# A change to a kernel

A Trainium2 kernel in raw Bass. Each change is traced through the code before it is run; then its result is given, and at the end why.

## The inputs

From the reference program:

~~~python
kernel_name = 'mk_adaln_d2_jaxref_r8_fe24c0'
~~~

The reference program's inputs, by name, type and shape:

~~~text
L0_attn_x: float32 [4, 1024, 128]
L0_attn_W_attn: float32 [128, 384]
L0_attn_b_attn: float32 [384]
L0_attn_W_proj: float32 [128, 128]
L0_attn_b_proj: float32 [128]
L0_ffn_gate_w: float32 [8, 128]
L0_ffn_experts_gate_up: float32 [8, 352, 128]
L0_ffn_experts_down: float32 [8, 128, 176]
L0_ffn_shared_gate_w: float32 [352, 128]
L0_ffn_shared_up_w: float32 [352, 128]
L0_ffn_shared_down_w: float32 [128, 352]
L0_ffn_shared_expert_gate_w: float32 [1, 128]
L0_c: float32 [4, 128]
L0_wmod: float32 [128, 768]
L1_attn_in_W: float32 [128, 128]
L1_attn_in_b: float32 [128]
L1_attn_log_dt: float32 [128]
L1_attn_C: float32 [128, 32, 2]
L1_attn_log_A_real: float32 [128, 32]
L1_attn_A_imag: float32 [128, 32]
L1_attn_D_skip: float32 [128]
L1_attn_glu_W: float32 [256, 128]
L1_attn_glu_b: float32 [256]
L1_attn_out_W: float32 [128, 128]
L1_attn_out_b: float32 [128]
L1_ffn_Wg: float32 [8, 128]
L1_ffn_W1: float32 [8, 352, 128]
L1_ffn_W2: float32 [8, 352, 128]
L1_ffn_W3: float32 [8, 128, 352]
L1_c: float32 [4, 128]
L1_wmod: float32 [128, 768]
~~~

## The kernel

This version passes the check below. Parts that the changes do not touch are left out, as marked.

~~~python
from contextlib import ExitStack
import numpy as np
import concourse.bass as bass
from concourse import mybir
F32 = mybir.dt.float32
BF16 = mybir.dt.bfloat16
U32 = mybir.dt.uint32
ALU = mybir.AluOpType
ACT = mybir.ActivationFunctionType
AX = mybir.AxisListType
P = 128
NB, T, C = 4, 1024, 128
TOK = NB * T
NT = TOK // P
TPB = T // P
ST = 512
NH, HD = 16, 8
HQ = 4
# ... lines 19 to 21 left out
KR = TERMS * HD
# ... lines 23 to 31 left out
def semaphore_of(nc, phase, name):
    s = phase.enter_context(nc.semaphore(name))
    phase.callback(nc.sync.sem_clear, s)
    return s
def after(eng, sem, n):
    if not (isinstance(n, int) and n <= 0):
        eng.wait_ge(sem, n)
# ... lines 39 to 47 left out
class Work:
    pass
class Chain:
    def __init__(self, eng, sem, base=0):
        self.eng, self.sem, self.base, self.n = eng, sem, base, 0
    def __call__(self, ins):
        self.n += 1
        ins.then_inc(self.sem, 1)
        self.eng.wait_ge(self.sem, self.base + self.n)
def batch_statistics(nc, link, w, b):
    v, st, s = nc.vector, w.bnst, slice(b * TPB, (b + 1) * TPB)
    for t in range(b * TPB, (b + 1) * TPB):
        ins = v.bn_stats(st[:, t, :], w.x[:, t, :])
    link(ins)
    v.tensor_tensor(w.mean[:, s], st[:, s, 1], st[:, s, 4], ALU.add)
    v.tensor_tensor(w.t0[:, s], st[:, s, 1], st[:, s, 4], ALU.subtract)
    link(v.tensor_tensor(w.t1[:, s], st[:, s, 2], st[:, s, 5], ALU.add))
    v.tensor_scalar(w.mean[:, s], w.mean[:, s], 0.5, None, ALU.mult)
    v.tensor_tensor(w.t0[:, s], w.t0[:, s], w.t0[:, s], ALU.mult)
    link(v.tensor_scalar(w.t1[:, s], w.t1[:, s], 1.0 / C, EPS, ALU.mult, ALU.add))
    return v.scalar_tensor_tensor(out=w.t1[:, s], in0=w.t0[:, s], scalar=0.25, in1=w.t1[:, s], op0=ALU.mult, op1=ALU.add)
def front_phase(nc, w, d, m):
    with ExitStack() as ctx:
        sb = lambda n, s, t=F32: ctx.enter_context(nc.sbuf_tensor(n, s, t))
        ps = lambda n, s, t=F32: ctx.enter_context(nc.psum_tensor(n, s, t))
        sem = lambda n: semaphore_of(nc, ctx, n)
        NS = 2 * NB
# ... lines 75 to 98 left out
        st_step, var_done, root_done, shifted = sem("st_step"), sem("var_done"), sem("root_done"), sem("shifted")
# ... lines 100 to 104 left out
        with nc.Block() as block:
            @block.sync
            def _(sp):
# ... lines 108 to 126 left out
                sp.dma_start(w.bv[:], d.b_attn[2 * C:].rearrange("(o c) -> o c", o=1).to_broadcast([P, C])).then_inc(bv_in, 16)
# ... lines 128 to 134 left out
                sp.dma_start(w.bo[:], d.b_proj.rearrange("(o c) -> o c", o=1).to_broadcast([P, C])).then_inc(cst_in, 16)
# ... lines 136 to 174 left out
            def _(dve):
# ... lines 176 to 178 left out
                def statistics(b):
                    dve.wait_ge(x_in[b], 16)
                    batch_statistics(nc, link, w, b).then_inc(var_done, 1)
                def shifts(b):
                    dve.wait_ge(root_done, b + 1)
                    t = tiles_of(b)
                    link(v.reciprocal(w.rstd[:, t], w.t1[:, t]))
                    v.scalar_tensor_tensor(out=shift[:, t], in0=w.mean[:, t], scalar=-1.0, in1=w.rstd[:, t], op0=ALU.mult,
                                           op1=ALU.mult).then_inc(shifted, 1)
# ... lines 188 to 268 left out
            def _(act):
                def root(b):
                    act.wait_ge(var_done, b + 1)
                    of_batch = w.t1[:, b * TPB:(b + 1) * TPB]
                    nc.scalar.activation(of_batch, of_batch, ACT.Sqrt).then_inc(root_done, 1)
# ... lines 274 to 392 left out
OPENING = [0, 3]
# ... lines 394 to 396 left out
PBUF = [0, 1, 2, 3, 0, 1, 2, 0, 1, 3]
# ... lines 398 to 405 left out
NTI = len(TITEMS)
LAST = [max(m for m, units in enumerate(TITEMS) if any(c == cc for cc, u in units)) for c in range(NCH)]
# ... lines 408 to 412 left out
NS = len(SITEMS)
# ... lines 414 to 417 left out
def _ring():
    before = [("s", 0, n) for n in range(NS)] + [("s", 1, 0), ("s", 1, 1), (MAXT, 0, 0), ("s", 1, 2)]
    out = {(t, m): [] for t in range(NQUAD + 1) for m in range(NTI)}
    for t in range(1, NQUAD):
        for n in range(3 if t == 1 else 0, NS):
            at = place_of(t, n)
            out[at // NTI, at % NTI].append(("s", t, n))
        at = place_of(t, NS - 1) + 3
# ... lines 426 to 437 left out
PAIR = 2 * T
# ... lines 439 to 445 left out
def load_quad(sp, w, d, t):
    b, quad, buf = t // NQ, t % NQ, w.qk[t % 4]
    row = 0
    for n, rows in enumerate((3, 2, 1)):
        for side, term, step in ((0, n, 0), (1, 0, C * T)):
            for s in range(2):
                at = b * (3 * C * T) + quad * (HD * HQ * T) + (side * NB * 3 + term) * (C * T) + s * PAIR
# ... lines 453 to 456 left out
def attention_phase(nc, w, d):
    with ExitStack() as ctx:
        sb = lambda n, s, t=F32: ctx.enter_context(nc.sbuf_tensor(n, s, t))
        ps = lambda n, s, t=F32: ctx.enter_context(nc.psum_tensor(n, s, t))
        sem = lambda n: semaphore_of(nc, ctx, n)
# ... lines 462 to 496 left out
        with nc.Block() as block:
            @block.gpsimd
            def _(pool):
# ... lines 500 to 511 left out
                def residual(b):
                    if b == 0:
                        pool.wait_ge(gate_in, 16)
                    nc.gpsimd.tensor_tensor(gated_bias[:, b], w.gate[:, 0, b], w.bo[:], ALU.mult).then_inc(bias_gated, 1)
# ... lines 516 to 533 left out
            def _(sp):
                def max_to_rows(t):
                    sp.wait_ge(s_free, MAX_AT[t])
                    for s in range(2):
                        for r in range(2):
                            at = 64 * s + KR + r
# ... lines 540 to 560 left out
            def _(pe):
# ... lines 562 to 636 left out
                def after_item(t, m):
                    for c in range(NCH):
                        at = NTI * t + m - LAST[c] - (4 if c in OPENING else 3)
# ... lines 640 to 652 left out
            def _(act):
# ... lines 654 to 656 left out
                for t in range(NQUAD):
                    for m, units in enumerate(TITEMS):
# ... lines 659 to 664 left out
                        at = PBUF[c] * HQ + u
# ... lines 666 to 715 left out
def project_phase(nc, w, d):
    with ExitStack() as ctx:
        sb = lambda n, s, t=F32: ctx.enter_context(nc.sbuf_tensor(n, s, t))
        ps = lambda n, s, t=F32: ctx.enter_context(nc.psum_tensor(n, s, t))
        sem = lambda n: semaphore_of(nc, ctx, n)
# ... lines 721 to 724 left out
        po = ps("po", [P, 2, ST])
        y_in, y_tr, y_T, o_ps, o_step, x_done = sem("y_in"), sem("y_tr"), sem("y_T"), sem("o_ps"), sem("o_step"), sem("x_done")
        with nc.Block() as block:
# ... lines 728 to 737 left out
            def _(pe):
# ... lines 739 to 745 left out
                def project(b, u):
# ... lines 747 to 751 left out
                    ins.then_inc(o_ps, 1)
                staged(pe, 2 * NB, (0, transpose), (1, project))
            @block.vector
            def _(dve):
# ... lines 756 to 760 left out
                def residual(b, u):
                    s = 2 * b + u
                    dve.wait_ge(o_ps, s + 1)
# ... lines 764 to 766 left out
                    xs = w.x[:, bass.ds(b * TPB + u * 4, 4), :]
                    nc.vector.tensor_tensor(xs, xs, o[u][:], ALU.add).then_inc(x_done, 1)
# ... lines 769 to 777 left out
EMPTY = NE * RTILES
XROWS = (EMPTY + NE) * P
# ... lines 780 to 782 left out
def weights_parts(nc, w, d, layer, ctx, banks_of, freed):
# ... lines 784 to 788 left out
    sem = lambda n: semaphore_of(nc, ctx, f"{n}_w{layer}")
# ... lines 790 to 797 left out
    def load(sp, e):
        if e == NE:
            u, srcs, dn_src = WB, (d.sg, d.su), d.sd
        else:
            u, srcs, dn_src = e % WB, [a[e] for a in ups], down[e]
            if e >= WB:
                sp.wait_ge(w_tr, place(e - WB) + 1)
        if layer == 0 and e < NE:
            sp.wait_ge(zeroed, 1)
            sp.dma_start(rows[u][:, 0:2], srcs[0].rearrange("(k r) c -> r k c", k=2)[0:P]).then_inc(w_in[u], 16)
            sp.dma_start(rows[u][0:48, 2], srcs[0][I + P:2 * I]).then_inc(w_in[u], 16)
            sp.dma_start(rows[u][64:112, 2], srcs[0][P:I]).then_inc(w_in[u], 16)
        else:
            for k, src in enumerate(srcs):
                sp.dma_start(rows[u][:, k], src.rearrange("(n p) c -> p n c", p=R)).then_inc(w_in[u], 16)
        sp.dma_start(dn[u][:, 0:dn_src.shape[1]], dn_src).then_inc(w_in[u], 16)
# ... lines 814 to 841 left out
        ins = nc.scalar.copy(dst[0:cs[0], 0:len(full), :], bank[0:cs[0], 0:len(full) * C].rearrange("p (m c) -> p m c", c=C))
# ... lines 843 to 845 left out
    def clear(pool):
# ... lines 847 to 851 left out
def route_parts(nc, w, d, layer, ctx, bank):
    NR = NE + 1 if layer == 0 else NE
# ... lines 854 to 867 left out
    sem = lambda n: semaphore_of(nc, ctx, f"{n}_{layer}")
# ... lines 869 to 892 left out
    r_in, r_tr, r_step = sem("r_in"), sem("r_tr"), sem("r_step")
    var_done, root_done, h_done, tr_done, hT_done, h_kept = (sem("var_done"), sem("root_done"), sem("h_done"),
# ... lines 895 to 941 left out
    def tail(sp, e):
        if e == 0:
            sp.wait_ge(tails_set, 1)
        at = sp.value_load(w.tail[0:1, e:e + 1], min_val=0, max_val=XROWS - P)
        sp.dma_start(d.xg[layer][bass.ds(at, P), :], w.empty[:, e]).then_inc(tails_out, 16)
    def gpsimd_part(pool):
        if layer == 0:
            clear_rows(pool)
        for k in range(2):
            nc.gpsimd.iota(w.h[k][:, :, C:C + 1].bitcast(U32), pattern=[[P, NT], [0, 1]], base=k * TOK,
                           channel_multiplier=1).then_inc(ids_set, 1)
        pool.wait_ge(ids_set, 2)
    def scatter(pool, n):
# ... lines 955 to 959 left out
        nc.gpsimd.indirect_dma_start(out=d.xg[layer], out_offset=bass.IndirectOffsetOnAxis(ap=w.slot[:, k, t:t + 1], axis=0),
                                     in_=w.h[k][:, t, :], in_offset=None).then_inc(scattered[b], 16)
    link = Chain(nc.vector, r_step)
    def tables(dve, wave):
# ... lines 964 to 967 left out
        got = count[:, wave]
        if last:
            link(v.tensor_tensor(off[:], got, first_row[:], ALU.add))
            v.tensor_copy(w.tail[:], off[:]).then_inc(tails_set, 1)
            dve.wait_ge(tails_set, 1)
        link(v.tensor_scalar(nt[:], got, 63.5 if last else -63.5, 1.0 / P, ALU.add, ALU.mult))
# ... lines 974 to 982 left out
        link(v.tensor_tensor_scan(out=off[:], data0=w.iota[:, 1:2].to_broadcast([P, NE]), data1=nt[:], initial=0.0,
# ... lines 984 to 986 left out
        link(v.tensor_tensor(ge[:, 0:n], iota.rearrange("p (i o) -> p i o", o=1).to_broadcast([P, n, NE]),
                             off[:].rearrange("p (o e) -> p o e", o=1).to_broadcast([P, n, NE]), ALU.is_ge))
        v.tensor_tensor(jump[:, 0:n], ge[:, 0:n], skip[:].rearrange("p (o e) -> p o e", o=1).to_broadcast([P, n, NE]), ALU.mult)
# ... lines 990 to 995 left out
        link(v.tensor_tensor(digits, digits, w.octal[:].rearrange("p (o j) -> p o j", o=1).to_broadcast([P, n // UN, UN]), ALU.mult))
# ... lines 997 to 1008 left out
    def vector_part(dve):
        v = nc.vector
        weight = lambda k, b: w.h[k][:, tiles_of(b), C + 1:C + 2].rearrange("p t o -> p (t o)")
        def statistics(b):
            batch_statistics(nc, link, w, b).then_inc(var_done, 1)
        def rows(b):
            dve.wait_ge(root_done, b + 1)
            link(v.reciprocal(w.rstd[:, tiles_of(b)], w.t1[:, tiles_of(b)]))
            for u in range(2):
# ... lines 1018 to 1023 left out
                link(v.tensor_tensor(h, h, w.modr[:, 2 * layer + 1, b:b + 1, :].to_broadcast([P, 4, C]), ALU.mult))
                v.tensor_tensor(h, h, w.modr[:, 2 * layer, b:b + 1, :].to_broadcast([P, 4, C]), ALU.add).then_inc(h_done, 1)
        def experts_of(b):
# ... lines 1027 to 1033 left out
            if layer == 0:
                v.tensor_tensor(ex[:, s, :], top[:, s, :], top[:, s, 0:1].to_broadcast([P, TPB, 8]), ALU.subtract).then_inc(sub_done, 1)
# ... lines 1036 to 1039 left out
            eb = w.iota[:, 0:NE].rearrange("p (e o) -> p e o", o=1).to_broadcast([P, NE, TPB])
            for k in range(2):
                of_k = idf[:, s, k:k + 1].rearrange("p t o -> p o t").to_broadcast([P, NE, TPB])
# ... lines 1043 to 1051 left out
        def places(b):
# ... lines 1053 to 1064 left out
            ins = v.tensor_tensor(row[:], rank_ps.rearrange("p (e t) -> p e t", e=NE),
                                  first_row[:].rearrange("p (e o) -> p e o", o=1).to_broadcast([P, NE, TPB]), ALU.add)
# ... lines 1067 to 1087 left out
        statistics(0)
# ... lines 1089 to 1091 left out
        statistics(1)
# ... lines 1093 to 1095 left out
        for b in range(NB):
# ... lines 1097 to 1102 left out
            if b + 1 < NB:
                if b + 2 < NB:
                    statistics(b + 2)
# ... lines 1106 to 1113 left out
    def scalar_part(act):
        def root(b):
            act.wait_ge(var_done, b + 1)
            nc.scalar.activation(w.t1[:, tiles_of(b)], w.t1[:, tiles_of(b)], ACT.Sqrt).then_inc(root_done, 1)
# ... lines 1118 to 1138 left out
        def shared_out(s):
            act.wait_ge(d_ps, M * (s + 1))
            for j in range(4):
                t = 4 * s + j
                ins = nc.scalar.activation(w.sh[:, t, :], pd[:, s % 2, j * C:(j + 1) * C], ACT.Copy, scale=w.shw[:, t:t + 1])
# ... lines 1144 to 1170 left out
    def tensor_part(pe):
# ... lines 1172 to 1178 left out
        def logits(s):
# ... lines 1180 to 1182 left out
            for j in range(4):
                at = (4 * u + j) * NR
                ins = nc.tensor.matmul(logits_ps[:, at:at + NR], hT[:, s % HB, j * C:(j + 1) * C], w.rt[:], start=True, stop=True)
# ... lines 1186 to 1243 left out
    made = Work()
    made.sync, made.gpsimd, made.vector, made.scalar, made.tensor = sync_part, gpsimd_part, vector_part, scalar_part, tensor_part
    made.scatter, made.tables, made.tail, made.tails_out = scatter, tables, tail, tails_out
    made.tables_set, made.ranked, made.w_read, made.w_copied, made.sh_out = tables_set, ranked, w_read, w_copied, sh_out
    return made
def experts_parts(nc, w, d, layer, ctx, bank, routed):
# ... lines 1250 to 1255 left out
    sem = lambda n: semaphore_of(nc, ctx, f"{n}_{layer}")
# ... lines 1257 to 1266 left out
    yo = [sb(f"yo{u}", [P, C]) for u in range(UN)]
    place = sb("place", [P, UN], U32)
    pT, pd = [bank[:, 0, 0:P], bank[:, 6, 0:P]], [bank[:, 1, 0:C], bank[:, 7, 0:C]]
# ... lines 1270 to 1276 stand in the diff
        words, reached = {}, []
        def expert(n):
            if n in first_of and n not in reached:
# ... lines 1280 to 1285 left out
    def sync_part(sp):
        rows = d.xg[layer].rearrange("(i p) c -> i p c", p=P)
        for n in range(NSLOT):
# ... lines 1289 to 1299 left out
            at = sp.value_load(w.tile_row[0:1, n:n + 1], min_val=0, max_val=EMPTY + NE - 1)
            sp.dma_start(xt[n % UN][:], rows[bass.ds(at, 1)][0]).then_inc(x_in[n % UN], 16)
            if layer == 1 and waves[0][1] <= n < waves[0][1] + NE:
                routed.tail(sp, n - waves[0][1])
    def clear(pool):
        for u in range(WST):
            ins = pool.memset(hid[u][:, 1, :], 0.0)
        ins.then_inc(hid_set, 1)
    def scatter(pool, n):
        u = n % UN
        pool.wait_ge(y_done, n + 1)
        nc.gpsimd.indirect_dma_start(out=d.yk, out_offset=bass.IndirectOffsetOnAxis(ap=place[:, u:u + 1], axis=0),
                                     in_=yo[u][:], in_offset=None).then_inc(y_out[u], 16)
    def scalar_part(act):
# ... lines 1314 to 1318 left out
        def lay_up(n):
            after(act, up_ps, n - WST + 1)
            e = expert(n)
            nc.scalar.copy(up_at[n % WST][:, M * P:M * P + 352], w.up[:, bass.ds(e, 1)][:, 0, 1, :]).then_inc(up_laid, 1)
# ... lines 1323 to 1345 left out
    def vector_part(dve):
        expert = expert_reader(dve)
        def lay_gate(n):
            after(dve, up_ps, n - WST + 1)
            e = expert(n)
            of_e = w.up[:, bass.ds(e, 1)][:, 0, 0, :]
            nc.vector.tensor_copy(up_at[n % WST][:, 0:of_e.shape[-1]], of_e).then_inc(gate_laid, 1)
# ... lines 1353 to 1364 left out
        def gated(b):
            of_batch = w.sh[:, b * TPB:(b + 1) * TPB, :]
            nc.vector.tensor_tensor(of_batch, of_batch, w.gate[:, 1, b:b + 1, :].to_broadcast([P, TPB, C]), ALU.mult).then_inc(sh_gated, 1)
# ... lines 1368 to 1374 stand in the diff
        else:
            for u in range(WST):
                for k in range(2):
                    ins = nc.vector.memset(up_at[u][:, k * M * P + 352:(k + 1) * M * P], 0.0)
            ins.then_inc(pads_set, 1)
# ... lines 1380 to 1391 left out
    def tensor_part(pe):
# ... lines 1393 to 1397 left out
        def up(n):
            pe.wait_ge(in_T, n + 1)
            pe.wait_ge(gate_laid, n + 1)
# ... lines 1401 to 1405 left out
            else:
                pe.wait_ge(up_laid, n + 1)
# ... lines 1408 to 1412 left out
        def down(n):
# ... lines 1414 to 1416 left out
            wt = w.down[:, bass.ds(e, 1)][:, 0]
# ... lines 1418 to 1425 left out
        else:
            pe.wait_ge(pads_set, 1)
        for n in range(-2, NSLOT + 1):
# ... lines 1429 to 1431 left out
                up(n + 1)
            if 0 <= n - 1 < NSLOT:
# ... lines 1434 to 1440 stand in the diff
    gat = [[w.h[k][:].rearrange("p t c -> p (t c)")[:, u * ST:(u + 1) * ST].rearrange("p (j c) -> p j c", j=4) for u in range(4)]
           for k in range(2)]
    got = [sem(f"got{u}") for u in range(4)]
    c_step, x_done, stored = sem("c_step"), sem("x_done"), sem("x_stored")
    def sync_part(sp):
        for s in range(2 * NB):
            u = s % 4
            after(sp, x_done, s - 3)
            for k in range(2):
                at = k * TOK + s * ST
                sp.dma_start(gat[k][u], d.yk[at:at + ST, :].rearrange("(j p) c -> p j c", p=P)).then_inc(got[u], 16)
    def vector_part(dve):
        v = nc.vector
        link = Chain(dve, c_step)
        for s in range(2 * NB):
            u, b = s % 4, s // 2
            dve.wait_ge(got[u], 16 * 2 * (s // 4 + 1))
            a0, a1 = gat[0][u], gat[1][u]
            link(v.tensor_tensor(a0, a0, a1, ALU.add))
            link(v.tensor_tensor(a0, a0, w.gate[:, 3, b:b + 1, :].to_broadcast([P, 4, C]), ALU.mult))
            v.tensor_tensor(w.x[:, 4 * s:4 * s + 4, :], w.x[:, 4 * s:4 * s + 4, :], a0, ALU.add).then_inc(x_done, 1)
    def scalar_part(act):
        xo = d.out.rearrange("b (n p) c -> p (b n) c", p=P)
        for s in range(2 * NB):
            act.wait_ge(x_done, s + 1)
            act.dma_start(xo[:, 4 * s:4 * s + 4, :], w.x[:, 4 * s:4 * s + 4, :]).then_inc(stored, 16)
        act.wait_ge(stored, 16 * 2 * NB)
# ... lines 1468 to 1473 stand in the diff
        routed = route_parts(nc, w, d, layer, ctx, bank)
        experts = experts_parts(nc, w, d, layer, ctx, bank, routed)
        if layer == 1:
            combined = combine_parts(nc, w, d, ctx)
        with nc.Block() as block:
            @block.sync
            def _(sp):
                routed.sync(sp)
# ... lines 1482 to 1488 stand in the diff
                if layer == 0:
                    experts.clear(pool)
                routed.gpsimd(pool)
                ahead = 2 * NT if layer == 0 else ROWS_AHEAD
                for n in range(ahead):
                    routed.scatter(pool, n)
                for n in range(NSLOT):
                    experts.scatter(pool, n)
                    if ahead + n < 2 * NT:
                        routed.scatter(pool, ahead + n)
            @block.vector
# ... lines 1500 to 1506 stand in the diff
                routed.scalar(act)
                experts.scalar(act)
# ... lines 1509 to 1511 left out
            def _(pe):
                routed.tensor(pe)
                experts.tensor(pe)
# ... lines 1515 to 1522 left out
def s4_phase(nc, w, d, m):
    m.u_all = w.v[:].rearrange("p a b c -> p (a b c)").rearrange("p (c t) -> p c t", t=NT)
    m.h_keep = w.sh
    s4_core(nc, w, d, m)
    s4_gate(nc, w, d, m)
def s4_parameter_parts(nc, w, d, m, ctx, pm, px, spare):
    glub, inb, outb, dskip, cols = m.glub, m.inb, m.outb, m.dskip, m.cols
    sb = lambda n, s, t=F32: ctx.enter_context(nc.sbuf_tensor(n, s, t))
    sem = lambda n: semaphore_of(nc, ctx, n)
# ... lines 1532 to 1541 left out
    gflat, rflat, aflat = (x[:].rearrange("p k b c -> p (k b c)") for x in (w.gate, w.modr, w.moda))
# ... lines 1543 to 1563 left out
    def loads(sp):
# ... lines 1565 to 1574 left out
        sp.dma_start(inb[:], d.in_b.rearrange("(o c) -> o c", o=1).to_broadcast([P, C])).then_inc(s_in, 16)
        sp.dma_start(outb[:], d.out_b.rearrange("(o c) -> o c", o=1).to_broadcast([P, C])).then_inc(s_in, 16)
# ... lines 1577 to 1590 left out
    def rates(pool):
# ... lines 1592 to 1596 left out
        nc.gpsimd.tensor_copy(drows.rearrange("g (c n) -> g c n", c=CG),
                              drow.rearrange("g (c o) -> g c o", o=1).to_broadcast([NG, CG, NSTATE])).then_inc(rates_set, 1)
    def gpsimd(pool):
        g = nc.gpsimd
        link = Chain(pool, p_step)
        by_l = w.iota[:, 0:LW].rearrange("p (o l) -> p o l", o=1).to_broadcast([P, GI, LW])
        pool.wait_ge(zeroed, 1)
        pool.wait_ge(c_step, 2)
        for n in range(NI):
# ... lines 1606 to 1609 left out
            link(g.tensor_tensor(ph, by_l, cols[:, PH_, gs].rearrange("p (g o) -> p g o", o=1).to_broadcast([P, GI, LW]), ALU.mult))
            link(g.tensor_scalar(mag[n], ph, ROUND, ROUND, ALU.add, ALU.subtract))
            g.tensor_tensor(ph, ph, mag[n], ALU.subtract).then_inc(phase_done, 1)
        for n in range(NI):
# ... lines 1614 to 1622 left out
            for a, k in enumerate((CR_, CI_)):
                ins = g.tensor_tensor(cdiag[n % 2][:, :, a, 0:CG], cols[:, k, gs].rearrange("p (g o) -> p g o", o=1).to_broadcast([P, GI, CG]),
                                      own[:, a, :].rearrange("p (o c) -> p o c", o=1).to_broadcast([P, GI, CG]), ALU.mult)
# ... lines 1626 to 1700 left out
    link = Chain(nc.vector, c_step)
# ... lines 1702 to 1710 left out
        link(v.scalar_tensor_tensor(out=cols[:, R_, :], in0=ea[:], scalar=-1.0, in1=edt[:], op0=ALU.mult, op1=ALU.mult))
        link(v.scalar_tensor_tensor(out=cols[:, PH_, :], in0=edt[:], scalar=1.0 / (2.0 * np.pi), in1=raw[:, 0, :], op0=ALU.mult, op1=ALU.mult))
# ... lines 1713 to 1719 left out
    def coefficients(dve):
        v = nc.vector
        dve.wait_ge(e_done, 5)
        v.tensor_tensor(zz[:, 0:2, :], zz[:, 0:2, :], ex[:, 0:1, :].to_broadcast([P, 2, NG]), ALU.mult)
# ... lines 1724 to 1744 left out
    made = Work()
    made.loads, made.coefficient_loads, made.rates, made.gpsimd = loads, coefficient_loads, rates, gpsimd
    made.stored_behind, made.powers_kept, made.kernel_kept = stored_behind, powers_kept, kernel_kept
    made.coefficient_columns, made.weights, made.tensor, made.scalar = coefficient_columns, weights, tensor, scalar
    made.exponentials, made.phases, made.coefficients = exponentials, phases, coefficients
    return made
def s4_core(nc, w, d, m):
    cols, inT, inb, u_all, h = m.cols, m.inT, m.inb, m.u_all, m.h_keep
    NI = NG // GI
    CI = GI * CG
    with ExitStack() as ctx:
        sb = lambda n, s, t=F32: ctx.enter_context(nc.sbuf_tensor(n, s, t))
        sem = lambda n: semaphore_of(nc, ctx, n)
# ... lines 1758 to 1760 left out
        h_c = sb("h_c", [P, NG, 2, NT])
        s_all, h_all = sb("s_all", [P, TPB, NG, 2, NB]), sb("h_all", [P, TPB, NG, 2, NB])
        q = sb("hq", [P, 2, NG, 2, NB])
        y_odd, shift = sb("y_odd", [P, ST]), sb("shift4", [P, NT])
        bank = ctx.enter_context(nc.psum_tensor("s4_banks", [P, 8, ST], F32))
        matrix = lambda x, at: x[:, at:at + CI * P].rearrange("p (c l) -> p c l", l=P)
        flat, vflat = arena[:].rearrange("p a x -> p (a x)"), vr[:].rearrange("p n a g l -> p (n a g l)")
# ... lines 1768 to 1782 stand in the diff
        y_st = [sem(f"y_st{u}") for u in range(2)]
        with nc.Block() as block:
            @block.sync
            def _(sp):
# ... lines 1787 to 1807 stand in the diff
                    matrix_in(n)
                for n in (6, 7):
                    sp.wait_ge(t_ps, n - 5)
                    matrix_in(n)
                for n in range(NI):
                    sp.wait_ge(y_out, n + 1)
                    dst = bass.AP(d.yt.tensor, n * (CI * TOK), [[P, P], [CG * TOK, GI], [1, P]])
                    sp.dma_start(dst, yl[n % 2]).then_inc(y_st[n % 2], 16)
                for u in range(2):
                    sp.wait_ge(y_st[u], 16 * (NI // 2))
            @block.vector
# ... lines 1819 to 1834 stand in the diff
                    link(v.reciprocal(w.rstd[:, t], w.t1[:, t]))
                    v.scalar_tensor_tensor(out=shift[:, t], in0=w.mean[:, t], scalar=-1.0, in1=w.rstd[:, t], op0=ALU.mult,
                                           op1=ALU.mult).then_inc(shifted, 1)
                def rows(b):
                    dve.wait_ge(norm_done, b + 1)
                    for s in (2 * b, 2 * b + 1):
                        hs = h[:, 4 * s:4 * s + 4, :]
                        link(v.tensor_tensor(hs, hs, w.moda[:, 1, b:b + 1, :].to_broadcast([P, 4, C]), ALU.mult))
                        v.tensor_tensor(hs, hs, w.moda[:, 0, b:b + 1, :].to_broadcast([P, 4, C]), ALU.add).then_inc(h_done, 1)
                def inputs_out(s):
                    dve.wait_ge(u_ps, s + 1)
                    dst = u_all.rearrange("p c t -> p t c")[:, 4 * s:4 * s + 4, :]
                    v.tensor_tensor(dst, bank[:, 2 + s % 2, :].rearrange("p (j c) -> p j c", j=4),
                                    inb[:].rearrange("p (o c) -> p o c", o=1).to_broadcast([P, 4, C]), ALU.add).then_inc(u_out, 1)
                def states_out(n):
                    dve.wait_ge(s_ps, n + 1)
# ... lines 1851 to 1866 stand in the diff
                    rows(b)
                    if 0 < b < NB - 1:
                        inputs_out(2 * b - 2)
                        inputs_out(2 * b - 1)
                inputs_out(2 * NB - 2)
# ... lines 1872 to 1877 stand in the diff
                for t in range(1, TPB):
                    hp = h_all[:, t - 1].rearrange("p g a b -> p g (a b)")
                    for k, a in enumerate((DR_, DI_)):
                        cb = cols[:, a, :].rearrange("p (g o) -> p g o", o=1).to_broadcast([P, NG, 2 * NB])
# ... lines 1882 to 1887 left out
                for k in range(4):
                    gs = slice(k * PIECE, (k + 1) * PIECE)
                    hr, hi = (h_all[:, :, gs, a, :].rearrange("p t g b -> p g b t") for a in range(2))
                    cb = lambda a: cols[:, a, gs].rearrange("p (g o u) -> p g o u", o=1, u=1).to_broadcast([P, PIECE, NB, TPB])
# ... lines 1892 to 1894 left out
                    v.tensor_tensor(by_tile(qc[:, 2, gs]), hr, cb(CI_), ALU.mult)
                    link(v.tensor_tensor(by_tile(qc[:, 3, gs]), hi, cb(CR_), ALU.mult))
# ... lines 1897 to 1909 stand in the diff
                    of_batch = w.t1[:, b * TPB:(b + 1) * TPB]
                    act.wait_ge(var_done, b + 1)
# ... lines 1912 to 1917 stand in the diff
                    ins.then_inc(norm_done, 1)
                def transposed(s):
# ... lines 1920 to 1944 left out
            def _(pe):
# ... lines 1946 to 1958 left out
                def turn(n):
                    pe.wait_ge(p_in[n // 2], 16)
# ... lines 1961 to 1965 left out
                def states(n):
                    after(pe, s_out, n - 3)
                    for g in range(GI):
                        for a in range(2):
                            at = (2 * g + a) * NT
                            for c in range(CG):
                                r = slice(c * NSTATE, (c + 1) * NSTATE)
                                ins = nc.tensor.matmul(bank[r, n % 4, at:at + NT], vr[:, n, a, g, r], u_all[:, (n * GI + g) * CG + c, :],
                                                       start=True, stop=True, skip_group_check=True, tile_position=(0, c * NSTATE))
                    ins.then_inc(s_ps, 1)
                def local_part(n):
                    pe.wait_ge(tz_in[n], 16)
                    for g in range(GI):
                        for c in range(CG):
                            ins = nc.tensor.matmul(bank[c * NT:(c + 1) * NT, (4 + n) % 8, g * P:(g + 1) * P], u_all[:, n * CI + g * CG + c, :],
                                                   tz[n][:, g * CG + c, :], start=g == 0, stop=False, skip_group_check=True,
                                                   tile_position=(0, c * NT))
# ... lines 1983 to 2012 left out
def s4_gate(nc, w, d, m):
    gluT, glub, outT = m.gluT, m.glub, m.outT
    with ExitStack() as ctx:
        sb = lambda n, s, t=F32: ctx.enter_context(nc.sbuf_tensor(n, s, t))
        ps = lambda n, s, t=F32: ctx.enter_context(nc.psum_tensor(n, s, t))
        sem = lambda n: semaphore_of(nc, ctx, n)
        yT = [sb(f"gyT{u}", [P, ST]) for u in range(2)]
        sig = [sb(f"gsig{u}", [P, ST]) for u in range(2)]
        y2 = [sb(f"gy2{u}", [P, ST]) for u in range(2)]
        o = [sb(f"go{u}", [P, 4, C]) for u in range(2)]
# ... lines 2023 to 2029 stand in the diff
                def load(b, u):
                    s = 2 * b + u
                    after(sp, z_ps, s - 1)
                    sp.dma_start(yT[u][:], d.yt[:, bass.ds(s * ST, ST)]).then_inc(y_in[u], 16)
                staged(sp, 2 * NB, (0, load))
            @block.tensor
            def _(pe):
                def gates(b, u):
                    s = 2 * b + u
                    pe.wait_ge(y_in[u], 16 * b + 16)
                    after(pe, y2_done, s - 1)
                    for k in range(2):
                        ins = nc.tensor.matmul(pz[:, 2 * u + k, :], gluT[:, k, :], yT[u][:], start=True, stop=True)
                    ins.then_inc(z_ps, 1)
# ... lines 2044 to 2050 stand in the diff
                staged(pe, 2 * NB, (0, gates), (1, project))
            @block.scalar
            def _(act):
                def sigmoid(b, u):
                    s = 2 * b + u
                    act.wait_ge(z_ps, s + 1)
                    after(act, y2_done, s - 1)
                    nc.scalar.activation(sig[u][:], pz[:, 2 * u + 1, :], ACT.Sigmoid, bias=glub[:, 1:2]).then_inc(sg_done, 1)
                staged(act, 2 * NB, (0, sigmoid))
            @block.vector
            def _(dve):
                v = nc.vector
                def gated(b, u):
                    s = 2 * b + u
                    dve.wait_ge(sg_done, s + 1)
                    after(dve, o_ps, s - 1)
                    v.scalar_tensor_tensor(out=y2[u][:], in0=pz[:, 2 * u, :], scalar=glub[:, 0:1], in1=sig[u][:],
                                           op0=ALU.add, op1=ALU.mult).then_inc(y2_done, 1)
                def residual(b, u):
# ... lines 2070 to 2077 stand in the diff
def program(nc, d):
    d.qk = nc.dram_tensor("qk", [2, NB, 3, C, T], BF16, kind="Internal").ap()
    d.xg = [nc.dram_tensor(f"xg{layer}", [XROWS, XW], F32, kind="Internal").ap() for layer in range(2)]
    d.yk = nc.dram_tensor("yk", [2 * TOK + 2 * NE * P, C], F32, kind="Internal").ap()
    d.modrows = nc.dram_tensor("modrows", [10, NB, C], F32, kind="Internal").ap()
    d.powers = nc.dram_tensor("powers", [P, 2, NG, LW], F32, kind="Internal").ap()
    d.yt = nc.dram_tensor("yt", [C, TOK], F32, kind="Internal").ap()
    d.kpad = nc.dram_tensor("kpad", [C, 2 * P], F32, kind="Internal").ap()
    w = Work()
    with ExitStack() as ctx:
        sb = lambda n, shape, t=F32: ctx.enter_context(nc.sbuf_tensor(n, shape, t))
        w.x = sb("x", [P, NT, C])
# ... lines 2090 to 2094 left out
        w.bnst = sb("bnst", [P, NT, 6])
        w.mean, w.rstd, w.t0, w.t1 = (sb(n, [P, NT]) for n in ("mean", "rstd", "t0", "t1"))
        w.mod = sb("mod", [P, 2, NB])
        w.gate, w.modr = sb("gate", [P, 4, NB, C]), sb("modr", [P, 4, NB, C])
# ... lines 2099 to 2104 left out
        w.sh = w.y[:].rearrange("p a b c -> p (a b c)").rearrange("p (t c) -> p t c", c=C)
        m = Work()
        m.ident = w.ident
        m.inT, m.gluT, m.outT = sb("inT", [P, C]), sb("gluT", [P, 2, C]), sb("outT", [P, C])
        m.glub, m.inb, m.outb = sb("glub", [P, 2]), sb("inb", [P, C]), sb("outb", [P, C])
        m.dskip = sb("dskip", [P, NG // GI])
        m.cols = sb("cols", [P, 6, NG])
        operands = ExitStack()
        w.qk = [operands.enter_context(nc.sbuf_tensor(f"qk{b}", [P, 2, 2, T], BF16)) for b in range(4)]
        w.qk_in = [semaphore_of(nc, operands, f"qk_in{b}") for b in range(4)]
        w.ones_in = semaphore_of(nc, operands, "ones_in")
        w.term = [[operands.enter_context(nc.sbuf_tensor(f"term{u}_{n}", [P, 2, ST], BF16)) for n in range(3)] for u in range(2)]
        w.stored = [semaphore_of(nc, operands, f"stored{u}") for u in range(2)]
        with ExitStack() as first:
            sf = lambda n, shape, t=F32: first.enter_context(nc.sbuf_tensor(n, shape, t))
# ... lines 2120 to 2122 left out
            w.empty_out = semaphore_of(nc, first, "empty_out")
            front_phase(nc, w, d, m)
        attention_phase(nc, w, d)
        operands.close()
        project_phase(nc, w, d)
        w.slot = sb("slot", [P, 2, NT], U32)
# ... lines 2129 to 2137 stand in the diff
                w.down = so("down", [P, NE, (2, 3)[layer], C])
                w.h = [so(f"h{k}_", [P, NT, XW]) for k in range(2)]
                w.rt = so("rt", [P, (NE + 1, NE)[layer]])
# ... lines 2141 to 2152 left out
def _constants():
    bf16 = mybir.dt.np(BF16)
    at = np.arange(P)
    pos = np.arange(T, dtype=np.float32)
    timescale = np.float32(1250) ** (2.0 * np.arange(HD // 2, dtype=np.float32) / HD)
    angle = (pos[None, :] / timescale[:, None]).astype(np.float32)[at // HQ % (HD // 2)]
    return {
# ... lines 2160 to 2163 left out
        "maskb": np.where(at[None, :] > at[:, None], NEG, 0).astype(bf16),
        "trib": (at[:, None] < at[None, :]).astype(bf16),
# ... lines 2166 to 2186 left out
~~~

## The check

Each version is built for the chip and then run in the instruction-level simulator with its race detector on. The run must end, and the outputs must be finite and agree with the reference within bounds. A version can fail by a data race, a semaphore race, a deadlock, NaN or inf, wrong values, a read of memory that it has not written, or a refusal by the build. The simulator fills memory that was never written with NaN and refuses most reads of bytes that still belong to an earlier tile.

## Change 1, to the kernel above

~~~diff
--- before.py
+++ after.py
@@ -1270,7 +1270,8 @@
     pg, pu = [bank[:, 2], bank[:, 4]], [bank[:, 3], bank[:, 5]]
     x_in = [sem(f"xin{u}") for u in range(UN)]
     y_out = w.y_out[layer]
-    pads_set, hid_set, gate_laid, up_laid, sh_gated = sem("pads_set"), sem("hid_set"), sem("gate_laid"), sem("up_laid"), sem("sh_gated")
+    pads_set, hid_set, gate_laid, up_laid = sem("pads_set"), sem("hid_set"), sem("gate_laid"), sem("up_laid")
+    sh_gated, sh_added = sem("sh_gated"), sem("sh_added")
     in_ps, in_T, up_ps, s_done, hid_done, dn_ps, y_done = (
         sem("ein_ps"), sem("ein_T"), sem("eup_ps"), sem("es_done"), sem("ehid_done"), sem("edn_ps"), sem("ey_done"))
     def expert_reader(eng):
@@ -1368,7 +1369,7 @@
         def added(b):
             dve.wait_ge(sh_gated, b + 1)
             of_batch = slice(b * TPB, (b + 1) * TPB)
-            nc.vector.tensor_tensor(w.x[:, of_batch, :], w.x[:, of_batch, :], w.sh[:, of_batch, :], ALU.add)
+            nc.vector.tensor_tensor(w.x[:, of_batch, :], w.x[:, of_batch, :], w.sh[:, of_batch, :], ALU.add).then_inc(sh_added, 1)
         if layer == 0:
             dve.wait_ge(routed.sh_out, 2 * NB)
             dve.wait_ge(hid_set, 1)
@@ -1434,7 +1435,7 @@
                 down(n - 1)
     made = Work()
     made.sync, made.scatter, made.vector, made.scalar, made.tensor = sync_part, scatter, vector_part, scalar_part, tensor_part
-    made.clear = clear
+    made.clear, made.sh_added = clear, sh_added
     return made
 def combine_parts(nc, w, d, ctx):
     sem = lambda n: semaphore_of(nc, ctx, n)
@@ -1468,6 +1469,32 @@
     made = Work()
     made.sync, made.vector, made.scalar = sync_part, vector_part, scalar_part
     return made
+def first_sum(nc, w, d, ctx):
+    sem = lambda n: semaphore_of(nc, ctx, n)
+    flat = [a[:].rearrange("p a b c -> p (a b c)") for a in (w.v, w.y)]
+    gat = [[flat[s // 4][:, (2 * (s % 4) + k) * ST:(2 * (s % 4) + k + 1) * ST].rearrange("p (j c) -> p j c", j=4) for k in range(2)]
+           for s in range(2 * NB)]
+    got = [sem(f"got4{s}") for s in range(2 * NB)]
+    s_step, x_done, var_done = sem("sum_step"), sem("x_done4"), sem("c_var")
+    link = Chain(nc.vector, s_step)
+    def load(sp, s):
+        for k in range(2):
+            at = k * TOK + s * ST
+            sp.dma_start(gat[s][k], d.yk[at:at + ST, :].rearrange("(j p) c -> p j c", p=P)).then_inc(got[s], 16)
+    def combine(dve, s):
+        v = nc.vector
+        dve.wait_ge(got[s], 16 * 2)
+        a0, a1 = gat[s]
+        link(v.tensor_tensor(a0, a0, a1, ALU.add))
+        link(v.tensor_tensor(a0, a0, w.gate[:, 1, s // 2:s // 2 + 1, :].to_broadcast([P, 4, C]), ALU.mult))
+        xs = w.x[:, 4 * s:4 * s + 4, :]
+        v.tensor_tensor(xs, xs, a0, ALU.add).then_inc(x_done, 1)
+    def statistics(dve, b):
+        dve.wait_ge(x_done, 2 * b + 2)
+        batch_statistics(nc, link, w, b).then_inc(var_done, 1)
+    made = Work()
+    made.load, made.combine, made.statistics, made.x_done, made.var_done = load, combine, statistics, x_done, var_done
+    return made
 def layer_phase(nc, w, d, layer):
     with ExitStack() as ctx:
         bank = ctx.enter_context(nc.psum_tensor(f"banks_{layer}", [P, 8, ST], F32))
@@ -1482,7 +1509,11 @@
                 experts.sync(sp)
                 for u in range(UN):
                     sp.wait_ge(w.y_out[layer][u], 16 * (NSLOT // UN))
-                if layer == 1:
+                if layer == 0:
+                    sp.wait_ge(experts.sh_added, NB)
+                    for s in range(2 * NB):
+                        w.first.load(sp, s)
+                else:
                     combined.sync(sp)
             @block.gpsimd
             def _(pool):
@@ -1500,7 +1531,11 @@
             def _(dve):
                 routed.vector(dve)
                 experts.vector(dve)
-                if layer == 1:
+                if layer == 0:
+                    w.first.combine(dve, 0)
+                    w.first.combine(dve, 1)
+                    w.first.statistics(dve, 0)
+                else:
                     combined.vector(dve)
             @block.scalar
             def _(act):
@@ -1768,15 +1803,14 @@
         low = [matrix(flat, u * CI * P) for u in range(4)]
         tz = low + [matrix(vflat, (2 + u) * CI * P) for u in range(2)] + low[0:2]
         qc = vflat[:, 0:4 * NG * NT].rearrange("p (k g t) -> p k g t", k=4, g=NG)
-        gat = [[flat[:, (2 * s + k) * ST:(2 * s + k + 1) * ST].rearrange("p (j c) -> p j c", j=4) for k in range(2)] for s in range(2 * NB)]
         hflat = h_all[:].rearrange("p t g a b -> p (t g a b)")
         hT = [hflat[:, u * ST:(u + 1) * ST] for u in range(2)]
         yl = [x.rearrange("p (g l) -> p g l", g=GI) for x in (q[:].rearrange("p k g a b -> p (k g a b)"), y_odd[:])]
-        i_step, r_step, o_step = sem("i_step"), sem("r_step4"), sem("o_step4")
+        i_step, r_step = sem("i_step"), sem("r_step4")
         h_done, tr_done, hT_done, u_ps, u_out = (sem("sh_done"), sem("str_done"), sem("shT_done"), sem("u_ps"), sem("u_out"))
         s_ps, s_out, hc_done = sem("s_ps4"), sem("s_out4"), sem("hc_done")
-        p_in, got = [sem(f"p_in{k}") for k in range(4)], [sem(f"got4{s}") for s in range(2 * NB)]
-        x_done, var_done, root_done = sem("x_done4"), sem("c_var"), sem("c_root")
+        p_in, root_done = [sem(f"p_in{k}") for k in range(4)], sem("c_root")
+        x_done, var_done, combine, statistics = w.first.x_done, w.first.var_done, w.first.combine, w.first.statistics
         shifted, norm_done, turn_ps, turn_out = sem("shifted4"), sem("norm4"), sem("turn_ps"), sem("turn_out")
         tz_in = [sem(f"tz_in{n}") for n in range(NI)]
         t_ps, y_ps, y_out = sem("t_ps"), sem("y_ps"), sem("y_out4")
@@ -1787,21 +1821,12 @@
                 def matrix_in(n):
                     src = bass.AP(d.kpad.tensor, n * (CI * 2 * P) + 1, [[1, P], [2 * P, CI], [1, P]])
                     sp.dma_start(tz[n], src).then_inc(tz_in[n], 16)
-                def outputs_in(s):
-                    for k in range(2):
-                        at = k * TOK + s * ST
-                        sp.dma_start(gat[s][k], d.yk[at:at + ST, :].rearrange("(j p) c -> p j c", p=P)).then_inc(got[s], 16)
                 def powers_in(k):
                     gs = slice(2 * k * GI, 2 * (k + 1) * GI)
                     sp.dma_start(powr[:, :, gs, :], d.powers[:, :, gs, :]).then_inc(p_in[k], 16)
                 for k in range(4):
-                    outputs_in(2 * k)
-                    outputs_in(2 * k + 1)
-                    if k > 0:
-                        powers_in(k - 1)
-                powers_in(3)
+                    powers_in(k)
                 for n in range(4):
-                    sp.wait_ge(x_done, 2 * n + 2)
                     matrix_in(n)
                 sp.wait_ge(s_ps, NI)
                 for n in (4, 5):
@@ -1819,16 +1844,6 @@
             def _(dve):
                 v = nc.vector
                 link = Chain(dve, i_step)
-                def combine(s):
-                    dve.wait_ge(got[s], 16 * 2)
-                    a0, a1 = gat[s]
-                    link(v.tensor_tensor(a0, a0, a1, ALU.add))
-                    link(v.tensor_tensor(a0, a0, w.gate[:, 1, s // 2:s // 2 + 1, :].to_broadcast([P, 4, C]), ALU.mult))
-                    xs = w.x[:, 4 * s:4 * s + 4, :]
-                    v.tensor_tensor(xs, xs, a0, ALU.add).then_inc(x_done, 1)
-                def statistics(b):
-                    dve.wait_ge(x_done, 2 * b + 2)
-                    batch_statistics(nc, link, w, b).then_inc(var_done, 1)
                 def shifts(b):
                     dve.wait_ge(root_done, b + 1)
                     t = slice(b * TPB, (b + 1) * TPB)
@@ -1851,16 +1866,13 @@
                     src = bank[:, n % 4, 0:2 * GI * NT].rearrange("p (x t) -> p x t", t=TPB)
                     dst = s_all[:, :, n * GI:(n + 1) * GI].rearrange("p t g a b -> p (g a b) t")
                     v.tensor_copy(dst, src).then_inc(s_out, 1)
-                combine(0)
-                combine(1)
-                statistics(0)
                 for b in range(NB):
                     if b + 1 < NB:
-                        combine(2 * b + 2)
+                        combine(dve, 2 * b + 2)
                     shifts(b)
                     if b + 1 < NB:
-                        combine(2 * b + 3)
-                        statistics(b + 1)
+                        combine(dve, 2 * b + 3)
+                        statistics(dve, b + 1)
                     if b + 1 == NB:
                         inputs_out(2 * b - 2)
                         inputs_out(2 * b - 1)
@@ -1872,6 +1884,9 @@
                 inputs_out(2 * NB - 1)
                 for n in range(NI):
                     states_out(n)
+                    if n % 2 == 1:
+                        hb = h[:, n // 2 * TPB:(n // 2 + 1) * TPB, :]
+                        v.tensor_tensor(hb, hb, m.outb[:].rearrange("p (o c) -> p o c", o=1).to_broadcast([P, TPB, C]), ALU.add)
                 dve.wait_ge(s_out, NI)
                 link = Chain(dve, r_step)
                 link(v.memset(h_all[:, 0], 0.0))
@@ -1897,13 +1912,6 @@
                     v.tensor_tensor(h_c[:, gs, 0, :], qc[:, 0, gs], qc[:, 1, gs], ALU.subtract)
                     v.scalar_tensor_tensor(out=h_c[:, gs, 1, :], in0=qc[:, 2, gs], scalar=-1.0, in1=qc[:, 3, gs], op0=ALU.mult,
                                            op1=ALU.subtract).then_inc(hc_done, 1)
-                link = Chain(dve, o_step)
-                link(v.tensor_tensor(h[:], h[:], m.outb[:].rearrange("p (o c) -> p o c", o=1).to_broadcast([P, NT, C]), ALU.add))
-                for b in range(NB):
-                    hb = h[:, b * TPB:(b + 1) * TPB, :]
-                    ins = v.tensor_tensor(hb, hb, w.gate[:, 2, b:b + 1, :].to_broadcast([P, TPB, C]), ALU.mult)
-                link(ins)
-                v.tensor_tensor(w.x[:], w.x[:], h[:], ALU.add)
             @block.scalar
             def _(act):
                 def root(b):
@@ -1912,6 +1920,7 @@
                     nc.scalar.activation(of_batch, of_batch, ACT.Sqrt).then_inc(root_done, 1)
                 def norm(b):
                     act.wait_ge(shifted, b + 1)
+                    act.wait_ge(x_done, b + 5)
                     for t in range(b * TPB, (b + 1) * TPB):
                         ins = nc.scalar.activation(h[:, t, :], w.x[:, t, :], ACT.Identity, bias=shift[:, t:t + 1],
                                                    scale=w.rstd[:, t:t + 1])
@@ -2023,7 +2032,8 @@
         pz = ps("gpz", [P, 4, ST])
         po = ps("gpo", [P, 2, ST])
         y_in = [sem(f"gy_in{u}") for u in range(2)]
-        z_ps, sg_done, y2_done, o_ps, o_step, x_done = (sem("g" + n) for n in ("z_ps", "sg_done", "y2_done", "o_ps", "o_step", "x_done"))
+        z_ps, sg_done, y2_done, o_ps, o_read, o_step, x_done = (
+            sem("g" + n) for n in ("z_ps", "sg_done", "y2_done", "o_ps", "o_read", "o_step", "x_done"))
         with nc.Block() as block:
             @block.sync
             def _(sp):
@@ -2044,7 +2054,7 @@
                 def project(b, u):
                     s = 2 * b + u
                     pe.wait_ge(y2_done, s + 1)
-                    after(pe, o_step, s)
+                    after(pe, o_read, s - 1)
                     for j in range(4):
                         ins = nc.tensor.matmul(po[:, u, j * C:(j + 1) * C], y2[u][:, j * C:(j + 1) * C], outT[:], start=True, stop=True)
                     ins.then_inc(o_ps, 1)
@@ -2070,8 +2080,10 @@
                     s = 2 * b + u
                     dve.wait_ge(o_ps, s + 1)
                     link = Chain(dve, o_step, s)
-                    link(v.tensor_tensor(o[u][:], po[:, u, :].rearrange("p (j c) -> p j c", j=4),
-                                         w.gate[:, 2, bass.ds(b, 1), :].to_broadcast([P, 4, C]), ALU.mult))
+                    hs = m.h_keep[:, b * TPB + u * 4:b * TPB + u * 4 + 4, :]
+                    v.tensor_tensor(o[u][:], po[:, u, :].rearrange("p (j c) -> p j c", j=4), hs, ALU.add).then_inc(o_read, 1)
+                    dve.wait_ge(o_read, s + 1)
+                    link(v.tensor_tensor(o[u][:], o[u][:], w.gate[:, 2, bass.ds(b, 1), :].to_broadcast([P, 4, C]), ALU.mult))
                     xs = w.x[:, bass.ds(b * TPB + u * 4, 4), :]
                     v.tensor_tensor(xs, xs, o[u][:], ALU.add).then_inc(x_done, 1)
                 staged(dve, 2 * NB, (0, gated), (1, residual))
@@ -2129,9 +2141,12 @@
         w.shw = sb("shw", [P, NT])
         w.tile_expert = sb("tile_expert", [P, NSLOT // UN], mybir.dt.int32)
         w.tile_row, w.tail = sb("tile_row", [P, NSLOT], mybir.dt.int32), sb("tail", [P, NE], mybir.dt.int32)
+        sums = ExitStack()
+        w.first = first_sum(nc, w, d, sums)
         for layer in range(2):
             if layer == 1:
                 s4_phase(nc, w, d, m)
+                sums.close()
             with ExitStack() as own:
                 so = lambda n, shape: own.enter_context(nc.sbuf_tensor(f"{n}{layer}", shape, F32))
                 w.up = so("up", [P, NE, layer + 1, (GU, 352)[layer]])
~~~

### Trace

Step 1. The hunks in order.
- `experts_parts`: new semaphore `sh_added`, incremented by each `added(b)` and exported as `made.sh_added`.
- `first_sum`: new; `gat` views over `w.v` and `w.y`, semaphores `got4{s}`, `sum_step`, `x_done4`, `c_var`, and functions `load`, `combine`, `statistics`.
- `layer_phase` sync: layer 0 waits for `sh_added` at `NB`, then issues eight loads.
- `layer_phase` vector: layer 0 runs `combine` 0 and 1, then `statistics(0)`.
- `s4_core` setup: the arena `gat`, `got` and `o_step` go; `x_done`, `var_done`, `combine`, `statistics` come from `w.first`.
- `s4_core` sync: `outputs_in` goes, `powers_in` runs at once, and `matrix_in(0..3)` loses its `x_done` wait.
- `s4_core` vector: local `combine` and `statistics` go, with the three opening calls; `outb` is added to `h` in the state loop; the final gate and residual block goes.
- `s4_core` scalar: `norm(b)` gains `act.wait_ge(x_done, b + 5)`.
- `s4_gate`: new `o_read`; `residual` adds `m.h_keep` to `po` before gating; `project` waits on `o_read`.
- `program`: `sums` is opened before the loop and closed after `s4_phase`.

Step 2. `sh_added`. The increment is on the last instruction of `added(b)`, and the sync engine waits for `NB` = 4. `w.sh` is a view of `w.y`, which `load(4)` to `load(7)` overwrite. Four increments mean all four reads of `w.sh` are complete. The calls of `added` stand in left-out lines; the name and the count of 4 match one call per batch.

Step 3. The `gat` map. `w.y` viewed as `(t c)` with 32 tiles of 128 columns gives 4096 floats per partition. For s = 0, `gat[0]` takes `w.v` 0:512 and 512:1024. For s = 3 it takes 3072:3584 and 3584:4096. For s = 4 it takes `w.y` 0:512 and 512:1024, and for s = 7 it ends at 4096. In bounds. Each `load` increments `got[s]` by 16 twice, and `combine` waits for 32, the full count for both DMAs. The Trainium skill's DMA page makes the full increment the sign that data has landed.

Step 4. Does `load` read `d.yk` too early? The lines just above wait for `w.y_out[layer][u]` at `16 * (NSLOT // UN)` for each u, so the scatters into `d.yk` are complete. This closes.

Step 5. Values at the end of layer 0. `combine(0)` and `combine(1)` each end in `.then_inc(x_done, 1)`, so `x_done` = 2. `statistics(0)` waits for `2 * 0 + 2` = 2 and passes, then sets `var_done` = 1. Nothing clears these before `sums.close()`, which comes after `s4_phase`. So `s4_core` starts with `x_done` = 2 and `var_done` = 1.

Step 6. What does the new wait protect? `h` is `w.sh`, over `w.y`. `norm(0)` writes tiles 0..7, floats 0:1024, which are `gat[4]`. `norm(b)` therefore covers `gat[4 + b]`, read last by `combine(4 + b)`, whose completion makes `x_done` = b + 5. As protection the number is the right one.

Step 7. Can the wait be met in time? The vector loop after the change is, up to `rows(b)`: `combine(dve, 2 * b + 2)`, `shifts(b)`, `combine(dve, 2 * b + 3)`, `statistics(dve, b + 1)`, the `inputs_out` pair there when `b + 1 == NB`, then `rows(b)`. Line 1867 of the printed kernel is `rows(b)`, directly after the hunk that ends at 1866, so no line lies between.

First trip, b = 0:
- `combine(2)`: `x_done` = 3.
- `shifts(0)` waits for `root_done` 1. `root(0)` waits for `var_done` 1, already there, so `shifted` becomes 1.
- `combine(3)`: `x_done` = 4.
- `statistics(1)` waits for `2 * 1 + 2` = 4 and passes.
- `rows(0)` runs `dve.wait_ge(norm_done, b + 1)`, that is `norm_done` >= 1.

The scalar engine in `norm(0)` runs `act.wait_ge(shifted, 1)`, which passes, and then `act.wait_ge(x_done, 5)`. `x_done` stands at 4. `norm_done` is incremented only by `ins.then_inc(norm_done, 1)` at the end of `norm`.

Step 8. Could a fifth increment come from elsewhere? The only increment of `w.first.x_done` is the last line of `combine`, and every `combine` runs on the vector queue. `combine(4)` is the `2 * b + 2` call of trip b = 1, which the vector engine issues after `rows(0)`. The `x_done` names of `project_phase`, `combine_parts` and `s4_gate` are other semaphores. The vector queue is in order, so `combine(4)` cannot pass the wait. The cycle is: `rows(0)` needs `norm(0)`, `norm(0)` needs `combine(4)`, and `combine(4)` stands behind `rows(0)`.

Step 9. Does the unprinted order of the scalar calls (lines 1920 to 1944) open the cycle? Whatever calls come first, `norm_done` reaches 1 only after some `norm(b)`, each of which needs `x_done` >= b + 5, at least 5. No scalar instruction increments `x_done`. The cycle holds for any order there.

Step 10. Sync changes. `powers_in(0..3)` now goes out at once; the place of `powr` is in left-out lines. `matrix_in(0..3)` writes `low` in the arena, where the old `gat` was read; that reader is gone, so the removed waits on `x_done` go with it.

Step 11. The `outb` addition. It follows `states_out(n)` for n = 1, 3, 5, 7, taking batches 0..3 of `h`. By then `inputs_out(7)` has been issued after its `u_ps` wait, so the transposes that read `h` are past. The operands are SBUF on the vector engine, and the result is read in the next block.

Step 12. `s4_gate`. `project(s)` overwrites `po[:, u]`, last read by residual s - 2, which makes `o_read` = s - 1; `after(pe, o_read, s - 1)` matches. Bank u is the one concerned, and the other bank may be in use meanwhile. `residual` waits for `o_read` s + 1 before reading `o[u]`, and `Chain(dve, o_step, s)` counts one step per s as before. The addition has one PSUM input, as the Trainium skill's PSUM page allows.

Step 13. Ranking. The layer 0 additions leave no fault on the printed lines before `s4_core`. The stop in the first trip of the normalisation loop occurs on every schedule, since 4 increments can never satisfy a wait for 5. Some race in left-out lines is possible but not shown. The forecast is a deadlock between the vector and scalar engines at `rows(0)` and `norm(0)`.

Verdict before the run: it deadlocks (chance of passing: 2 in 100).

### Result

The version deadlocked.

~~~text
DeadlockException: Deadlock detected!
simulate(): machine quiescent with 63 timeline(s) still parked — deadlock:
  core 0 I-15770: parked on SemWait { wait: SyncWait { sync_type: semaphore, id: 154, ant_name: Some("s_ps4"), wait_mode: sem_ge_imm, wait_value: Some(8), wait_reg: None }, receive_overhead_ns: 0 }
  core 0 I-15832: parked on SemWait { wait: SyncWait { sync_type: semaphore, id: 145, ant_name: Some("norm4"), wait_mode: sem_ge_imm, wait_value: Some(1), wait_reg: None }, receive_overhead_ns: 7 }
  core 0 I-16062: parked on SemWait { wait: SyncWait { sync_type: semaphore, id: 231, ant_name: Some("x_done4"), wait_mode: sem_ge_imm, wait_value: Some(5), wait_reg: None }, receive_overhead_ns: 8 }
[cut]
~~~

## Trying a fix

Steps 7 to 9 found this fault. `norm4` parked at 1 is `rows(0)`; `x_done4` parked at 5 is `norm(0)`, with four combines issued. The `s_ps4` wait for 8 only follows behind; the message is cut. One repair is to issue `combine(4)` ahead of `rows(0)` and keep the protecting wait.

~~~diff
--- before.py
+++ after.py
@@ -1867,11 +1867,12 @@
                     dst = s_all[:, :, n * GI:(n + 1) * GI].rearrange("p t g a b -> p (g a b) t")
                     v.tensor_copy(dst, src).then_inc(s_out, 1)
+                combine(dve, 2)
                 for b in range(NB):
-                    if b + 1 < NB:
-                        combine(dve, 2 * b + 2)
                     shifts(b)
                     if b + 1 < NB:
                         combine(dve, 2 * b + 3)
                         statistics(dve, b + 1)
+                    if b + 2 < NB:
+                        combine(dve, 2 * b + 4)
                     if b + 1 == NB:
                         inputs_out(2 * b - 2)
~~~

Before `rows(b)` the count of `x_done` is now 5, 7, 8, 8, against waits of 5, 6, 7, 8. `statistics(b + 1)` still finds its 2 * b + 4, and each `combine` is called once. The even combines move earlier but touch only `gat` and `w.x` tiles of later batches. The main remaining risk is a fault the deadlock hid, such as a left-out use of `w.v` or `powr`; the printed lines show none, so a pass is likely. Chance of passing: 83 in 100.

The patched version passed the check.

The run confirms that issuing `combine(4)` ahead of `rows(0)` ends the cycle and that no hidden fault fails the check; the patched version was not run on a chip. The patch cures the fault and keeps the guard wait. Not every even combine moves earlier, as the try has it: `combine(2)` still stands between `statistics(0)` and `shifts(0)`, and only `combine(4)` and `combine(6)` move. The patch also puts `combine(6)` ahead of `rows(1)`, which `norm(1)` does not need, so `rows(1)` now stands behind it. Moving `combine(4)` alone would do by the count, but no run tested that.

## Why change 1 failed

The rule comes from the code: a wait must not need an increment issued later on a queue that is itself blocked by the waiter. The Trainium skill's PSUM page calls the VectorE and ScalarE queues strict FIFO, and its debugging page lists unsatisfiable semaphore waits as a cause. A chip would therefore hang too (not run). Before the change `gat` lay in the arena, apart from `h`, so `norm` needed no such wait.

The trace in hindsight. The forecast was right. Steps 7 and 8 decided it, and both hold. Step 6's reading of the wait as protection of `gat[4 + b]` recounts correctly. Step 9 met the unprinted scalar order and closed it for any order. Step 2 took the number of `added` calls from left-out lines, and step 10 left the place of `powr` open. The failing run stops too early to settle steps 11 and 12, but the patched version keeps those lines and passes the check. The trace did not ask whether `inputs_out`, which writes `w.v`, meets `gat[0]` to `gat[3]`; it starts at b = 1, after `combine(3)`.

To carry over. When a moved buffer gains a guard wait such as `x_done >= b + 5`, count for each trip, the first included, how many increments the producing queue issues before it blocks on the waiter's own result.
